# A change to a kernel

A Trainium2 kernel in Tile. Each change is traced through the code before it is run; then its result is given, and at the end why.

## The inputs

From the reference program:

~~~python
kernel_name = 'mk_gnn_ffn_d1_gnn_r8_6712c6'
~~~

The reference program's inputs, by name, type and shape:

~~~text
x: float32 [12500, 256]
src: int32 [200000]
dst: int32 [200000]
edge_weight: float32 [200000]
L0_gnn_W: float32 [256, 256]
L0_gnn_b: float32 [256]
L0_ffn_W_gat: float32 [256, 16]
L0_ffn_att_src: float32 [4, 4]
L0_ffn_att_dst: float32 [4, 4]
L0_ffn_b_gat: float32 [16]
L0_ffn_ln_gamma: float32 [16]
L0_ffn_ln_beta: float32 [16]
L0_ffn_W1: float32 [4, 256, 512]
L0_ffn_b1: float32 [4, 512]
L0_ffn_W2: float32 [4, 512, 256]
L0_ffn_b2: float32 [4, 256]
L0_ffn_edge_index: int32 [2, 131072]
~~~

## The kernel

This version passes the check below. Parts that the changes do not touch are left out, as marked.

~~~python
from contextlib import ExitStack
import concourse.bass as bass
import concourse.tile as tile
from concourse import mybir
from concourse._compat import with_exitstack
from concourse.masks import make_identity
F32 = mybir.dt.float32
I32 = mybir.dt.int32
BF = mybir.dt.bfloat16
AF = mybir.ActivationFunctionType
ALU = mybir.AluOpType
AX = mybir.AxisListType
PSUM = bass.MemoryType.PSUM
IND = bass.IndirectOffsetOnAxis
P = 128
N, D = 12500, 256
NT = 98
# ... lines 18 to 25 stand in the diff
L2 = (E2 + NPAD) // P
H, C = 4, 4
HC = H * C
ROW = HC + 2 * H
FF = 512
GT = 4
NG = (NT + GT - 1) // GT
OWN = 16384
LOW = -1.0e30
EPS = 1e-5
@with_exitstack
def gnn_gat_moe(ctx, tc, x, src, dst, edge_weight, W, b, W_gat, att_src, att_dst, b_gat, ln_gamma,
# ... lines 38 to 44 stand in the diff
    NODE = nc.dram_tensor("gat_nodes", (NPAD, ROW), F32).ap()
    RUN2 = nc.dram_tensor("gat_run", (P * L2, ROW), F32).ap()
    def rows_of(g):
        t0 = g * GT
        n = min(GT, NT - t0)
        return t0, n, min(N, (t0 + n) * P) - t0 * P
    def node_rows(table, t0, n):
        return table[t0 * P:(t0 + n) * P, :].rearrange("(t p) d -> p t d", p=P)
    def load_x(pool, g, eng):
        t0, n, rows = rows_of(g)
        full = rows // P
        xt = pool.tile([P, GT, D], F32, name="xt")
        eng.dma_start(xt[:, :full, :], node_rows(x, t0, full))
        if full < n:
            nc.vector.memset(xt[64:P, full, :], 0.0)
            eng.dma_start(xt[:TAIL, full, :], x[(t0 + full) * P:N, :])
        return xt
    def layernorm(pool, xt, n, yt):
        st = pool.tile([P, GT, 6], F32, name="st")
        mv = pool.tile([P, GT, 2], F32, name="mv")
        for i in range(n):
            nc.vector.bn_stats(st[:, i, :], xt[:, i, :])
            nc.vector.bn_aggr(mv[:, i, :], st[:, i, :])
        r = inv_sqrt(pool, mv[:, :n, 1], [P, GT], n)
        for i in range(n):
            nc.vector.tensor_scalar(yt[:, i, :], xt[:, i, :], mv[:, i, 0:1], r[:, i:i + 1],
                                    ALU.subtract, ALU.mult)
    def inv_sqrt(pool, var, shape, n):
        v = pool.tile(shape, F32, name="v_eps")
        s = pool.tile(shape, F32, name="root")
        r = pool.tile(shape, F32, name="rstd")
        nc.vector.tensor_scalar_add(v[:, :n], var, EPS)
        nc.scalar.activation(s[:, :n], v[:, :n], AF.Sqrt)
        nc.vector.reciprocal(r[:, :n], s[:, :n])
        nc.vector.tensor_mul(s[:, :n], r[:, :n], r[:, :n])
        nc.vector.tensor_mul(s[:, :n], s[:, :n], v[:, :n])
        nc.vector.tensor_scalar(s[:, :n], s[:, :n], -0.5, 1.5, ALU.mult, ALU.add)
        nc.vector.tensor_mul(r[:, :n], r[:, :n], s[:, :n])
        return r
    const = ctx.enter_context(tc.tile_pool(name="const", bufs=1))
    ident = const.tile([P, P], F32, name="ident")
    make_identity(nc, ident)
    identb = const.tile([P, P], BF, name="identb")
    nc.vector.tensor_copy(identb, ident)
    free = const.tile([P, P], F32, name="free")
    nc.gpsimd.iota(free, pattern=[[1, P]], base=0, channel_multiplier=0,
                   allow_small_or_imprecise_dtypes=True)
    freeb = const.tile([P, P], BF, name="freeb")
    nc.vector.tensor_copy(freeb, free)
    part = const.tile([P, 1], F32, name="part")
    nc.gpsimd.iota(part, pattern=[[0, 1]], base=0, channel_multiplier=1,
                   allow_small_or_imprecise_dtypes=True)
    before = const.tile([P, P], F32, name="before")
    nc.vector.tensor_scalar(before, free, part, None, ALU.is_lt)
    after = const.tile([P, P], F32, name="after")
# ... lines 100 to 143 stand in the diff
            nc.vector.tensor_copy(lo, i)
# ... lines 145 to 159 stand in the diff
            nc.vector.tensor_tensor(oh[:, :n, :], freeb[:, None, :NT].to_broadcast([P, n, NT]),
                                    hi[:, c0:c0 + n, None].to_broadcast([P, n, NT]), ALU.is_equal)
# ... lines 162 to 169 stand in the diff
            for i in range(n):
                nc.tensor.matmul(into, oh[:, i, :], ol[:, i, :], start=(c0 + i == 0),
                                 stop=(c0 + i == total - 1))
        def prefix(counts, name):
            cn = edges.tile([NT, P], F32, name="cn_" + name)
            nc.vector.tensor_copy(cn, counts)
            rs = small.tile([NT, 1], F32, name="row_sum")
            nc.vector.tensor_reduce(rs, cn, AX.X, ALU.add)
            pp = ps.tile([P, GT, P], F32, name="rows")
            nc.tensor.matmul(pp[:NT, 0, 0:1], after[:NT, :NT], rs, start=True, stop=True)
            first = small.tile([NT, 1], F32, name="first")
            nc.vector.tensor_copy(first, pp[:NT, 0, 0:1])
            inc = edges.tile([NT, P], F32, name="inc_" + name)
            nc.vector.tensor_tensor_scan(inc, ones[:NT, :], cn, first, ALU.mult, ALU.add)
            return cn, inc
        def by_node(table, into):
            pp = ps.tile([P, GT, P], F32, name="rows")
            nc.tensor.transpose(pp[:, 0, :NT], table, ident[:NT, :NT])
            nc.vector.tensor_copy(into, pp[:, 0, :NT])
        def scatter(idx, val):
            s = nc.gpsimd.indirect_dma_start(out=ORDER, out_offset=IND(ap=idx, axis=0), in_=val,
# ... lines 191 to 197 stand in the diff
            node = edges.tile([NT, P], F32, name="node")
            nc.gpsimd.iota(node, pattern=[[1, P]], base=0, channel_multiplier=P,
                           allow_small_or_imprecise_dtypes=True)
            last = edges.tile([NT, P], F32, name="last")
            nc.vector.tensor_add(last, inc, node)
            by_node(last, end2)
            own = edges.tile([NT, P], F32, name="own")
            nc.vector.tensor_sub(own, last, cn)
            own_i = edges.tile([P, NT], I32, name="own_i")
            by_node(own, own_i)
# ... lines 208 to 218 stand in the diff
                nc.tensor.transpose(pt[:, i, :], oh[:, i, :], identb)
            oht = hot.tile([NT, TB, P], F32, name="oht")
            nc.scalar.activation(oht, pt, AF.Copy)
            base = small.tile([P, TB], F32, name="base")
            inner = small.tile([P, TB], F32, name="inner")
            for q in range(0, TB, GT):
                rows = ps.tile([P, GT, P], F32, name="rows")
                for i in range(GT):
                    c = c0 + q + i
                    nc.tensor.transpose(rows[:, i, :], dst2f[:, c:c + 1].to_broadcast([P, P]), ident)
                for i in range(GT):
                    c = c0 + q + i
                    junk = small.tile([P, P], BF, name="junk")
                    nc.vector.scalar_tensor_tensor(junk, rows[:, i, :], dst2f[:, c:c + 1], before,
                                                   ALU.is_equal, ALU.mult,
                                                   accum_out=inner[:, q + i:q + i + 1])
            for i in range(TB):
                look = ps.tile([P, P], F32, name="look")
                nc.tensor.matmul(look, oht[:, i, :], state["next"], start=True, stop=True)
                if c0 + i + 1 < NC2:
                    nc.tensor.matmul(place, oh[:, i, :], ol[:, i, :], start=False, stop=False,
                                     skip_group_check=True)
                    nxt = small.tile([NT, P], F32, name="next")
                    nc.scalar.activation(nxt, place, AF.Copy)
                    state["next"] = nxt
                junk = small.tile([P, P], F32, name="junk2")
                nc.vector.scalar_tensor_tensor(junk, look, 1.0, ol[:, i, :], ALU.mult, ALU.mult,
                                               accum_out=base[:, i:i + 1])
# ... lines 247 to 278 stand in the diff
                if k == 0:
                    own_i, mark = sort_begin()
                    for t in range(NT):
                        scatter(own_i[:, t:t + 1], mark[:, t:t + 1])
                pos = sort_chunks(k * TB)
# ... lines 284 to 317 stand in the diff
        small = s2.enter_context(tc.tile_pool(name="small2", bufs=3))
        ps = s2.enter_context(tc.tile_pool(name="ps2", bufs=2, space=PSUM))
        w_in = wp.tile([P, 2, D], F32, name="w_in")
        nc.sync.dma_start(w_in, W.rearrange("(c p) i -> p c i", p=P))
        w_t = wp.tile([P, 2, D], F32, name="w_t")
        for i in range(2):
            pt = ps.tile([P, 2, P], F32, name="pt")
            for o in range(2):
                nc.tensor.transpose(pt[:, o, :], w_in[:, o, i * P:(i + 1) * P], ident)
            nc.vector.tensor_copy(w_t[:, i, :], pt.rearrange("p o q -> p (o q)"))
        b_row = wp.tile([1, D], F32, name="b_row")
        nc.sync.dma_start(b_row, b[None, :])
        wg = wp.tile([P, 2, HC], F32, name="wg")
        nc.sync.dma_start(wg, W_gat.rearrange("(c p) k -> p c k", p=P))
        att = wp.tile([P, 2, HC], F32, name="att")
        nc.sync.dma_start(att[:, 0, :], att_src.rearrange("h c -> (h c)")[None, :].to_broadcast([P, HC]))
        nc.sync.dma_start(att[:, 1, :], att_dst.rearrange("h c -> (h c)")[None, :].to_broadcast([P, HC]))
        for g in range(NG):
            t0, n, _ = rows_of(g)
# ... lines 337 to 348 stand in the diff
                for k in range(2):
                    nc.tensor.matmul(po, agt[:, k, :], w_t[:, k, :], start=(k == 0), stop=False)
                nc.tensor.matmul(po, ones[0:1, :], b_row, start=False, stop=True)
                nc.vector.tensor_add(x2[:, i, :], xt[:, i, :], po)
            nc.scalar.dma_start(node_rows(X2, t0, n), x2[:, :n, :])
            y = gp.tile([P, GT, D], F32, name="y")
            layernorm(small, x2, n, y)
            yt = gp.tile([P, 2, GT, P], F32, name="yt")
            ph = ps.tile([P, GT, HC], F32, name="ph")
            for i in range(n):
                pt = ps.tile([P, 2, P], F32, name="pt")
                for k in range(2):
                    nc.tensor.transpose(pt[:, k, :], y[:, i, k * P:(k + 1) * P], ident)
                nc.scalar.activation(yt[:, :, i, :], pt, AF.Copy)
                for k in range(2):
                    nc.tensor.matmul(ph[:, i, :], yt[:, k, i, :], wg[:, k, :], start=(k == 0),
                                     stop=(k == 1))
            nc.scalar.dma_start(YT[:, :, t0 * P:(t0 + n) * P].rearrange("k p m -> p k m"),
                                yt[:, :, :n, :].rearrange("p k t m -> p k (t m)"))
            nd = gp.tile([P, GT, ROW], F32, name="nd")
            nc.vector.tensor_copy(nd[:, :n, :HC], ph[:, :n, :])
            for k in range(2):
                pr = small.tile([P, GT, HC], F32, name="pr")
                nc.vector.tensor_mul(pr[:, :n, :], nd[:, :n, :HC],
                                     att[:, k, None, :].to_broadcast([P, n, HC]))
                nc.vector.tensor_reduce(nd[:, :n, HC + k * H:HC + (k + 1) * H],
# ... lines 375 to 380 stand in the diff
        big = s3.enter_context(tc.tile_pool(name="big", bufs=1))
        tmp = s3.enter_context(tc.tile_pool(name="tmp", bufs=2))
        ps = s3.enter_context(tc.tile_pool(name="ps3", bufs=2, space=PSUM))
        G = big.tile([P, L2, ROW], F32, name="G")
        order = big.tile([P, L2], I32, name="order")
        nc.sync.dma_start(order, ORDER.rearrange("(p l) o -> p (l o)", l=L2))
        own = big.tile([P, L2], F32, name="own2")
        nc.vector.tensor_scalar(own, order, float(OWN), None, ALU.is_ge)
        nc.vector.scalar_tensor_tensor(order, own, -float(OWN), order, ALU.mult, ALU.add)
        for t in range(L2):
            nc.gpsimd.indirect_dma_start(out=G[:, t, :], out_offset=None, in_=NODE,
                                         in_offset=IND(ap=order[:, t:t + 1], axis=0))
        keep = big.tile([P, L2], F32, name="keep2")
        nc.vector.tensor_scalar(keep, own, -1.0, 1.0, ALU.mult, ALU.add)
        through = big.tile([P, 1], F32, name="through")
        nc.vector.tensor_reduce(through, keep, AX.X, ALU.min)
        a_src, a_dst = G[:, :, HC:HC + H], G[:, :, HC + H:ROW]
        def to_rows(v, n):
            pt = ps.tile([P, P], F32, name="pt3")
            nc.tensor.transpose(pt[:n, :], v, ident)
            r = tmp.tile([P, P], F32, name="as_rows")
            nc.vector.tensor_copy(r[:n, :], pt[:n, :])
            return r
        def carried(fac, v, n, op0, op1, least):
            f, e = to_rows(fac, n), to_rows(v, n)
            r = tmp.tile([P, P + 1], F32, name="carried")
            nc.vector.memset(r[:n, 0:1], least)
            nc.vector.tensor_tensor_scan(r[:n, 1:], f[:n, :], e[:n, :], least, op0, op1)
            pt = ps.tile([P, P], F32, name="pt3")
            nc.tensor.transpose(pt[:, :n], r[:n, 0:P], ident[:n, :n])
            c = big.tile([P, n], F32, name=f"carry_{n}_{least}")
            nc.vector.tensor_copy(c, pt[:, :n])
            return c
        nc.vector.tensor_mul(a_dst, a_dst, own[:, :, None].to_broadcast([P, L2, H]))
        v4 = big.tile([P, H], F32, name="v4")
        for h in range(H):
            t = tmp.tile([P, L2], F32, name="scan")
            nc.vector.tensor_tensor_scan(t, keep, a_dst[:, :, h], 0.0, ALU.mult, ALU.add)
            nc.vector.tensor_copy(v4[:, h:h + 1], t[:, L2 - 1:L2])
        c4 = carried(through.to_broadcast([P, H]), v4, H, ALU.mult, ALU.add, 0.0)
        for h in range(H):
            nc.vector.tensor_tensor_scan(a_dst[:, :, h], keep, a_dst[:, :, h], c4[:, h:h + 1],
                                         ALU.mult, ALU.add)
        nc.vector.tensor_add(a_src, a_src, a_dst)
        nc.vector.scalar_tensor_tensor(a_src, a_src, 0.2, a_src, ALU.mult, ALU.max)
        nc.vector.tensor_scalar(own, own, LOW, None, ALU.mult)
        m = big.tile([P, H, L2 + 1], F32, name="m")
        for h in range(H):
            nc.vector.tensor_tensor_scan(m[:, h, 1:], own, a_src[:, :, h], LOW, ALU.add, ALU.max)
            nc.vector.tensor_copy(v4[:, h:h + 1], m[:, h, L2:L2 + 1])
        low = big.tile([P, 1], F32, name="low")
        nc.vector.tensor_scalar(low, through, -LOW, LOW, ALU.mult, ALU.add)
        m0 = carried(low.to_broadcast([P, H]), v4, H, ALU.add, ALU.max, LOW)
        for h in range(H):
            nc.vector.tensor_copy(m[:, h, 0:1], m0[:, h:h + 1])
            nc.vector.tensor_tensor_scan(m[:, h, 1:], own, a_src[:, :, h], m0[:, h:h + 1], ALU.add,
                                         ALU.max)
        before_m, now_m = (m[:, :, k:L2 + k].rearrange("p h l -> p l h") for k in (0, 1))
        nc.vector.tensor_sub(a_dst, before_m, now_m)
        nc.vector.tensor_scalar_min(a_dst, a_dst, 0.0)
        nc.scalar.activation(a_dst, a_dst, AF.Exp)
        nc.vector.tensor_mul(a_dst, a_dst, keep[:, :, None].to_broadcast([P, L2, H]))
        nc.vector.tensor_sub(a_src, a_src, now_m)
        nc.scalar.activation(a_src, a_src, AF.Exp)
        for h in range(H):
            hh = G[:, :, h * C:(h + 1) * C]
            nc.vector.tensor_mul(hh, hh, a_src[:, :, h:h + 1].to_broadcast([P, L2, C]))
        pd = big.tile([P, H], F32, name="pd")
        nc.vector.tensor_sub(pd, m0, m[:, :, L2])
        nc.vector.tensor_scalar_min(pd, pd, 0.0)
        nc.scalar.activation(pd, pd, AF.Exp)
        nc.vector.tensor_scalar(pd, pd, through, None, ALU.mult)
        NS = HC + H
        head = [ch // C if ch < HC else ch - HC for ch in range(NS)]
        vs = big.tile([P, NS], F32, name="vs")
        fs = big.tile([P, NS], F32, name="fs")
        for ch in range(NS):
            t = tmp.tile([P, L2], F32, name="scan")
            nc.vector.tensor_tensor_scan(t, a_dst[:, :, head[ch]], G[:, :, ch], 0.0, ALU.mult,
                                         ALU.add)
            nc.vector.tensor_copy(vs[:, ch:ch + 1], t[:, L2 - 1:L2])
            nc.vector.tensor_copy(fs[:, ch:ch + 1], pd[:, head[ch]:head[ch] + 1])
        cs = carried(fs, vs, NS, ALU.mult, ALU.add, 0.0)
        for ch in range(NS):
            nc.vector.tensor_tensor_scan(G[:, :, ch], a_dst[:, :, head[ch]], G[:, :, ch],
                                         cs[:, ch:ch + 1], ALU.mult, ALU.add)
# ... lines 467 to 469 left out
    with ExitStack() as s4:
        one = s4.enter_context(tc.tile_pool(name="one", bufs=1))
        def spread(ap, name):
            t = one.tile([P, HC], F32, name=name)
            nc.sync.dma_start(t, ap[None, :].to_broadcast([P, HC]))
            return t[:, None, :].to_broadcast([P, NT, HC])
        bg, ga, be = spread(b_gat, "bg"), spread(ln_gamma, "ga"), spread(ln_beta, "be")
        R = one.tile([P, NT, ROW], F32, name="R")
        for t in range(NT):
            nc.gpsimd.indirect_dma_start(out=R[:, t, :], out_offset=None, in_=RUN2,
                                         in_offset=IND(ap=end2[:, t:t + 1], axis=0))
# ... lines 481 to 483 left out
        ag = one.tile([P, NT, HC], F32, name="ag4")
        for h in range(H):
            s = slice(h * C, (h + 1) * C)
            nc.vector.tensor_mul(ag[:, :, s], R[:, :, s],
                                 den[:, :, h:h + 1].to_broadcast([P, NT, C]))
        nc.vector.tensor_add(ag, ag, bg)
        mu = one.tile([P, NT], F32, name="mu")
        nc.vector.tensor_reduce(mu, ag, AX.X, ALU.add)
        nc.vector.tensor_scalar(mu, mu, 1.0 / HC, None, ALU.mult)
        nc.vector.tensor_sub(ag, ag, mu[:, :, None].to_broadcast([P, NT, HC]))
        sq = one.tile([P, NT, HC], F32, name="sq")
        nc.vector.tensor_mul(sq, ag, ag)
        nc.vector.tensor_reduce(mu, sq, AX.X, ALU.add)
        nc.vector.tensor_scalar(mu, mu, 1.0 / HC, None, ALU.mult)
        r = inv_sqrt(one, mu, [P, NT], NT)
        nc.vector.tensor_mul(ag, ag, r[:, :, None].to_broadcast([P, NT, HC]))
        nc.vector.tensor_mul(ag, ag, ga)
        nc.vector.tensor_add(ag, ag, be)
        sc = one.tile([P, NT, C], F32, name="sc")
        nc.vector.tensor_reduce(sc, ag.rearrange("p t (h c) -> p t c h", c=C), AX.X, ALU.add)
        nc.vector.tensor_scalar(sc, sc, 1.0 / H, None, ALU.mult)
        rank = one.tile([P, NT, C], F32, name="rank")
        cmp = one.tile([P, NT], F32, name="cmp")
        for e in range(C):
            others = [j for j in range(C) if j != e]
            for k, j in enumerate(others):
                to = rank[:, :, e] if k == 0 else cmp
                nc.vector.tensor_tensor(to, sc[:, :, j], sc[:, :, e],
                                        ALU.is_ge if j < e else ALU.is_gt)
                if k:
                    nc.vector.tensor_add(rank[:, :, e], rank[:, :, e], cmp)
        nc.vector.tensor_scalar(rank, rank, 2.0, None, ALU.is_lt)
        top = one.tile([P, NT], F32, name="top")
        nc.vector.tensor_reduce(top, sc, AX.X, ALU.max)
        nc.vector.tensor_sub(sc, sc, top[:, :, None].to_broadcast([P, NT, C]))
        nc.scalar.activation(sc, sc, AF.Exp)
        nc.vector.tensor_mul(sc, sc, rank)
        nc.vector.tensor_reduce(top, sc, AX.X, ALU.add)
        nc.vector.reciprocal(top, top)
        nc.vector.tensor_mul(gate, sc, top[:, :, None].to_broadcast([P, NT, C]))
    with ExitStack() as s5:
        wp = s5.enter_context(tc.tile_pool(name="wp5", bufs=1))
        io = s5.enter_context(tc.tile_pool(name="io", bufs=3))
        hp = s5.enter_context(tc.tile_pool(name="hp", bufs=2))
        ps = s5.enter_context(tc.tile_pool(name="ps5", bufs=3, space=PSUM))
        NF = FF // P
        w_1 = wp.tile([P, C, 2, FF], F32, name="w_1")
        w_2 = wp.tile([P, C, NF, D], F32, name="w_2")
# ... lines 532 to 534 left out
        b_2 = wp.tile([C, D], F32, name="b_2")
# ... lines 536 to 539 left out
        pb = ps.tile([P, GT * P], F32, name="ph5")
        nc.tensor.transpose(pb[:, :C * NF], b_in, ident[:C * NF, :C * NF])
        nc.vector.tensor_copy(b_1, pb[:, :C * NF])
        for g in range(NG):
            t0, n, rows = rows_of(g)
            yt = io.tile([P, 2, GT * P], F32, name="yt5")
            nc.sync.dma_start(yt[:, :, :n * P],
                              YT[:, :, t0 * P:(t0 + n) * P].rearrange("k p m -> p k m"))
            o = io.tile([P, GT, D], F32, name="o5")
            nc.sync.dma_start(o[:, :n, :], node_rows(X2, t0, n))
            for i in range(n):
                pg = ps.tile([P, GT * P], F32, name="ph5")
                nc.tensor.transpose(pg[:C, :P], gate[:, t0 + i, :], ident)
                gt = hp.tile([C, P], F32, name="gt5")
                nc.vector.tensor_copy(gt, pg[:C, :P])
                po = ps.tile([P, D], F32, name="po5")
                nc.tensor.matmul(po, gt, b_2, start=True, stop=True)
                nc.vector.tensor_add(o[:, i, :], o[:, i, :], po)
            for e in range(C):
                hh = hp.tile([P, NF, GT * P], F32, name="hh")
                for f in range(NF):
                    ph = ps.tile([P, GT * P], F32, name="ph5")
# ... lines 562 to 566 left out
                for i in range(n):
                    po = ps.tile([P, D], F32, name="po5")
# ... lines 569 to 571 left out
                    nc.vector.scalar_tensor_tensor(o[:, i, :], po, gate[:, t0 + i, e:e + 1],
                                                   o[:, i, :], ALU.mult, ALU.add)
            full = rows // P
            nc.scalar.dma_start(node_rows(out, t0, full), o[:, :full, :])
            if full < n:
                nc.scalar.dma_start(out[(t0 + full) * P:N, :], o[:TAIL, full, :])
_INS = ["x", "src", "dst", "edge_weight", "L0_gnn_W", "L0_gnn_b", "L0_ffn_W_gat", "L0_ffn_att_src",
        "L0_ffn_att_dst", "L0_ffn_b_gat", "L0_ffn_ln_gamma", "L0_ffn_ln_beta", "L0_ffn_W1",
        "L0_ffn_b1", "L0_ffn_W2", "L0_ffn_b2", "L0_ffn_edge_index"]
def kernel(**inputs):
# ... lines 582 to 586 left out
    for name in _INS:
        a = np.ascontiguousarray(inputs[name])
        arrays[f"in_{name}"] = a
        args.append(nc.dram_tensor(f"in_{name}", a.shape, mybir.dt.from_np(a.dtype),
                                   kind="ExternalInput").ap())
    args.append(nc.dram_tensor("out_0", (N, D), F32, kind="ExternalOutput").ap())
# ... lines 593 to 596 left out
~~~

## The check

Each version is built for the chip and then run in the instruction-level simulator with its race detector on. The run must end, and the outputs must be finite and agree with the reference within bounds. A version can fail by a data race, a semaphore race, a deadlock, NaN or inf, wrong values, a read of memory that it has not written, or a refusal by the build. The simulator fills memory that was never written with NaN and refuses most reads of bytes that still belong to an earlier tile. Tile gives a tile its slot at its first write; tiles of one tag take their slots in the order in which the code first writes them, while other ready work may be reordered; a deadlock over slots is found when the kernel is built. The race detector takes semaphore waits and drains, with what follows from them, as order. Queue order serves between TensorE's matmuls and transposes, except in the row-tile case below; on another engine it does not order a compute instruction's write after an earlier compute instruction's read, whatever the distance. It also counts as data races, when nothing orders them, two engines on one PSUM bank and 32-partition quadrant, reads included; two matmuls from different row tiles of one tiling mode into one bank and quadrant; and two Pool instructions in which different Q7 cores both read or both write the same 16 partitions, the cores being counted from each operand's start partition. A wait on an engine's compute instruction covers its earlier compute instructions. Most reads of SBUF or PSUM bytes last written under another tensor's name are refused, padding included.

## Change 1, to the kernel above

~~~diff
--- before.py
+++ after.py
@@ -18,8 +18,8 @@
 NPAD = NT * P
 TAIL = N - (NT - 1) * P
 E = 200000
-L = 1563
-EPAD = P * L
+GQ = 4
+NQ = (E + GQ * P - 1) // (GQ * P)
 TB = 8
 E2 = 131072
 NC2 = E2 // P
@@ -38,7 +38,6 @@
                 ln_beta, W1, b1, W2, b2, edge_index, out):
     nc = tc.nc
     Z = nc.dram_tensor("z_rows", (NPAD, D), F32).ap()
-    RUN = nc.dram_tensor("run_rows", (EPAD + 1, D), F32).ap()
     ORDER = nc.dram_tensor("gat_order", (P * L2, 1), I32).ap()
     X2 = nc.dram_tensor("x2_rows", (NPAD, D), F32).ap()
     YT = nc.dram_tensor("y_t", (2, P, NPAD), F32).ap()
@@ -100,44 +99,101 @@
     nc.vector.tensor_scalar(after, free, part, None, ALU.is_gt)
     ones = const.tile([P, P], F32, name="ones")
     nc.vector.memset(ones, 1.0)
-    zero = const.tile([P, D], F32, name="zero")
-    nc.vector.memset(zero, 0.0)
-    end1 = const.tile([P, NT], I32, name="end1")
     end2 = const.tile([P, NT], I32, name="end2")
-    nc.scalar.dma_start(RUN[EPAD:EPAD + 1, :], zero[0:1, :])
+    wide = tc.alloc_tile_pool(name="wide", bufs=1)
+    acc_x = wide.tile([P, NT + 1, D], F32, name="acc_x")
+    nc.gpsimd.memset(acc_x, 0.0)
     with ExitStack() as s1:
         edges = s1.enter_context(tc.tile_pool(name="edges", bufs=1))
-        xp = s1.enter_context(tc.tile_pool(name="xp", bufs=3))
-        gat = s1.enter_context(tc.tile_pool(name="gathered", bufs=12))
-        wpool = s1.enter_context(tc.tile_pool(name="weighed", bufs=4))
-        run = s1.enter_context(tc.tile_pool(name="run", bufs=3))
-        hot = s1.enter_context(tc.tile_pool(name="hot", bufs=2))
         small = s1.enter_context(tc.tile_pool(name="small", bufs=2))
+        s0 = s1.enter_context(ExitStack())
+        prep = s0.enter_context(tc.tile_pool(name="prep", bufs=1))
+        xp = s0.enter_context(tc.tile_pool(name="xp", bufs=3))
         acc = s1.enter_context(tc.tile_pool(name="acc", bufs=1, space=PSUM))
         ps = s1.enter_context(tc.tile_pool(name="ps", bufs=2, space=PSUM))
-        def edge_load(ap, dt, fill, name):
-            t = edges.tile([P, L], dt, name=name)
-            nc.vector.memset(t[96:P, :], fill)
-            full = ap[0:(P - 1) * L].rearrange("(p l) -> p l", l=L)
-            nc.sync.dma_start(t[0:112, :], full[0:112, :])
-            nc.sync.dma_start(t[112:P - 1, :], full[112:P - 1, :])
-            nc.sync.dma_start(t[P - 1:P, 0:E - (P - 1) * L], ap[(P - 1) * L:E][None, :])
-            return t
-        src1 = edge_load(src, I32, 0, "src1")
-        dst1 = edge_load(dst, I32, 2 * OWN, "dst1")
-        w1 = edge_load(edge_weight, F32, 0.0, "w1")
+        full = E // P // P
+        rest = E // P - full * P
+        left = E % P
+        def chunk_load(ap, dt, pool, name):
+            t = prep.tile([P, full + 1, P], dt, name="chunk_rows")
+            nc.vector.memset(t[:, full, :], 0)
+            nc.sync.dma_start(t[:, :full, :],
+                              ap[0:full * P * P].rearrange("(k r e) -> r k e", r=P, e=P))
+            at = full * P * P
+            nc.sync.dma_start(t[:rest, full, :],
+                              ap[at:at + rest * P].rearrange("(r e) -> r e", e=P))
+            nc.sync.dma_start(t[rest:rest + 1, full, 0:left], ap[at + rest * P:E][None, :])
+            if dt != F32:
+                f = prep.tile([P, full + 1, P], F32, name="chunk_rows_f")
+                nc.vector.tensor_copy(f, t)
+                t = f
+            turned = pool.tile([P, (full + 1) * P], F32, name=name)
+            for k0 in range(0, full + 1, GT):
+                n = min(GT, full + 1 - k0)
+                pp = ps.tile([P, GT, P], F32, name="rows")
+                for k in range(n):
+                    nc.tensor.transpose(pp[:, k, :], t[:, k0 + k, :], ident)
+                nc.scalar.activation(turned[:, k0 * P:(k0 + n) * P],
+                                     pp[:, :n, :].rearrange("p k e -> p (k e)"), AF.Copy)
+            return turned
+        src_f = chunk_load(src, I32, prep, "src_f")
+        src1 = edges.tile([P, NQ * GQ], I32, name="src1")
+        nc.vector.tensor_copy(src1, src_f[:, :NQ * GQ])
+        dst_f = chunk_load(dst, I32, prep, "dst_f")[:, :NQ * GQ]
+        w1 = chunk_load(edge_weight, F32, edges, "w1")[:, :NQ * GQ]
         src2 = edges.tile([P, NC2], I32, name="src2")
-        dst2 = edges.tile([P, NC2], I32, name="dst2")
-        nc.sync.dma_start(dst2, edge_index[1].rearrange("(p c) -> p c", c=NC2))
         nc.sync.dma_start(src2, edge_index[0].rearrange("(p c) -> p c", c=NC2))
         for g in range(NG):
             t0, n, _ = rows_of(g)
             xt = load_x(xp, g, nc.sync)
-            zt = xp.tile([P, GT, D], F32, name="zt")
-            layernorm(small, xt, n, zt)
-            nc.scalar.dma_start(node_rows(Z, t0, n), zt[:, :n, :])
+            layernorm(small, xt, n, xt)
+            nc.scalar.dma_start(node_rows(Z, t0, n), xt[:, :n, :])
+        pb = ps.tile([P, NQ], F32, name="look")
+        by_group = dst_f.rearrange("p (q j) -> p q j", j=GQ)
+        nc.tensor.matmul(pb, ones[0:1, :], by_group[0:1, :, 0], start=True, stop=True)
+        first_f = prep.tile([P, NQ], F32, name="first_f")
+        nc.vector.tensor_copy(first_f, pb)
+        ahead = edges.tile([P, NQ, GQ], F32, name="ahead")
+        nc.vector.tensor_sub(ahead, by_group, first_f[:, :, None].to_broadcast([P, NQ, GQ]))
+        wq = edges.tile([P, NQ, GQ], F32, name="wq")
+        nc.vector.scalar_tensor_tensor(wq, ahead, float(P), w1.rearrange("p (q j) -> p q j", j=GQ),
+                                       ALU.is_lt, ALU.mult)
+        as_int = prep.tile([P, NQ * GQ], I32, name="chunk_rows_f")
+        nc.vector.tensor_copy(as_int, dst_f)
+        nc.vector.tensor_scalar(as_int, as_int, P - 1, None, ALU.bitwise_and)
+        lo_q = edges.tile([P, NQ * GQ], F32, name="lo_q")
+        nc.vector.tensor_copy(lo_q, as_int)
+        tile0 = edges.tile([P, NQ + 1], I32, name="tile0")
+        nc.vector.tensor_copy(tile0[:, :NQ], first_f)
+        within = prep.tile([P, NQ], F32, name="within")
+        nc.vector.tensor_scalar(as_int[:, :NQ], tile0[:, :NQ], P - 1, None, ALU.bitwise_and)
+        nc.vector.tensor_copy(within, as_int[:, :NQ])
+        nc.vector.tensor_scalar(tile0[:, :NQ], tile0[:, :NQ], 7, None, ALU.logical_shift_right)
+        in0 = edges.tile([P, NQ], F32, name="in0")
+        nc.vector.tensor_scalar(in0, within, part, None, ALU.is_le)
+        in1 = edges.tile([P, NQ], F32, name="in1")
+        nc.vector.tensor_scalar(in1, within, part, None, ALU.is_gt)
+        reach = prep.tile([P, NQ], F32, name="reach")
+        nc.vector.tensor_reduce(reach, ahead, AX.X, ALU.max)
+        more_f = prep.tile([P, 4], F32, name="more_f")
+        nc.vector.memset(more_f, 0.0)
+        for k in range(0, NQ, P):
+            n = min(P, NQ - k)
+            pp = ps.tile([P, GT, P], F32, name="rows")
+            nc.tensor.transpose(pp[:n, 0, :], reach[:, k:k + n], ident)
+            nc.vector.tensor_reduce(more_f[:n, k // P:k // P + 1], pp[:n, 0, :], AX.X, ALU.max)
+        more_row = prep.tile([1, 5 * P], F32, name="more_row")
+        nc.vector.memset(more_row, 0.0)
+        for k in range(4):
+            pp = ps.tile([P, GT, P], F32, name="rows")
+            nc.tensor.transpose(pp[0:1, 0, :], more_f[:, k:k + 1], ident)
+            nc.vector.tensor_copy(more_row[:, k * P:(k + 1) * P], pp[0:1, 0, :])
+        nc.vector.tensor_reduce(more_row[:, 4 * P:4 * P + 1], more_row[:, :4 * P], AX.X, ALU.max)
+        more = edges.tile([1, 5 * P], I32, name="more")
+        nc.vector.tensor_copy(more, more_row)
+        nc.vector.tensor_scalar(more, more, 7, None, ALU.logical_shift_right)
         def split(d, n, name):
-            i = edges.tile([P, n], I32, name="split_" + name)
+            i = prep.tile([P, n], I32, name="chunk_rows_f")
             lo = edges.tile([P, n], BF, name="lo_" + name)
             hi = edges.tile([P, n], BF, name="hi_" + name)
             nc.vector.tensor_scalar(i, d, P - 1, None, ALU.bitwise_and)
@@ -145,15 +201,14 @@
             nc.vector.tensor_scalar(i, d, 7, None, ALU.logical_shift_right)
             nc.vector.tensor_copy(hi, i)
             return lo, hi
-        keep = edges.tile([P, L], F32, name="keep")
-        nc.vector.memset(keep[:, 0:1], 0.0)
-        nc.vector.tensor_tensor(keep[:, 1:L], dst1[:, 1:L], dst1[:, 0:L - 1], ALU.is_equal)
-        dst1f = edges.tile([P, L], F32, name="dst1f")
-        nc.vector.tensor_copy(dst1f, dst1)
+        dst2 = prep.tile([P, NC2], I32, name="chunk_rows")
+        nc.sync.dma_start(dst2, edge_index[1].rearrange("(p c) -> p c", c=NC2))
         dst2f = edges.tile([P, NC2], F32, name="dst2f")
         nc.vector.tensor_copy(dst2f, dst2)
         lo2, hi2 = split(dst2, NC2, "2")
-        lo1, hi1 = split(dst1, L, "1")
+        s0.close()
+        hot = s1.enter_context(tc.tile_pool(name="hot", bufs=2))
+        gat = s1.enter_context(tc.tile_pool(name="gathered", bufs=16))
         def one_hots(lo, hi, c0, n):
             oh = hot.tile([P, TB, NT], BF, name="oh_hi")
             ol = hot.tile([P, TB, P], BF, name="oh_lo")
@@ -162,8 +217,7 @@
             nc.vector.tensor_tensor(ol[:, :n, :], freeb[:, None, :].to_broadcast([P, n, P]),
                                     lo[:, c0:c0 + n, None].to_broadcast([P, n, P]), ALU.is_equal)
             return oh, ol
-        count1 = acc.tile([NT, P], F32, name="count1")
-        count2 = acc.tile([NT, P], F32, name="count2")
+        count2 = acc.tile([NT, P], F32, name="place")
         def count(into, lo, hi, c0, total):
             n = min(TB, total - c0)
             oh, ol = one_hots(lo, hi, c0, n)
@@ -191,7 +245,6 @@
                                              in_offset=None)
             tc.declare_no_dep(s.ins, group="order", reason="each writes its own places")
             tc.add_to_no_dep_group("order", s.ins)
-        place = acc.tile([NT, P], F32, name="place")
         state = {}
         def sort_begin():
             cn, inc = prefix(count2, "2")
@@ -208,11 +261,13 @@
             mark = edges.tile([P, NT], I32, name="mark")
             nc.gpsimd.iota(mark, pattern=[[P, NT]], base=OWN, channel_multiplier=1)
             nc.vector.tensor_scalar_add(own, own, 1.0)
+            place = state["place"] = acc.tile([NT, P], F32, name="place")
             nc.tensor.matmul(place, ident[:NT, :NT], own, start=True, stop=False,
                              skip_group_check=True)
             state["next"] = own
             return own_i, mark
         def sort_chunks(c0):
+            place = state["place"]
             oh, ol = one_hots(lo2, hi2, c0, TB)
             pt = ps.tile([NT, TB, P], BF, name="oh_t", bufs=1)
             for i in range(TB):
@@ -247,32 +302,40 @@
             pos = small.tile([P, TB], I32, name="pos", bufs=4)
             nc.vector.tensor_add(pos, base, inner)
             return pos
-        nblk = (L + TB - 1) // TB
         n2 = NC2 // TB
-        half = n2 // 2
+        half = NQ // 4
         todo = {}
         for k in range(n2):
             todo.setdefault(k * half // n2, []).append(("count2", k))
-            todo.setdefault(half + k * (nblk - half) // n2, []).append(("sort", k))
-        prev = zero
-        for bk in range(nblk):
-            t0 = bk * TB
-            n = min(TB, L - t0)
-            rt = run.tile([P, TB, D], F32, name="rt")
-            for j in range(n):
-                t = t0 + j
+            todo.setdefault(half + k * (NQ - half) // n2, []).append(("sort", k))
+        def window(q, idx, lo, w, chunks):
+            win = ps.tile([P, D], F32, name="win")
+            for j in chunks:
                 gt = gat.tile([P, D], F32, name="gt")
                 nc.gpsimd.indirect_dma_start(out=gt, out_offset=None, in_=Z,
-                                             in_offset=IND(ap=src1[:, t:t + 1], axis=0))
-                wt = wpool.tile([P, D], F32, name="wt")
-                nc.scalar.activation(wt, gt, AF.Copy, scale=w1[:, t:t + 1])
-                nc.vector.scalar_tensor_tensor(rt[:, j, :], prev, keep[:, t:t + 1], wt, ALU.mult,
-                                               ALU.add)
-                prev = rt[:, j, :]
-            nc.sync.dma_start(RUN[:EPAD, :].rearrange("(p l) d -> p l d", l=L)[:, t0:t0 + n, :],
-                              rt[:, :n, :])
-            count(count1, lo1, hi1, t0, L)
-            for what, k in todo.get(bk, []):
+                                             in_offset=IND(ap=idx[:, j:j + 1], axis=0))
+                oh = hot.tile([P, P], F32, name="oh_w", bufs=6)
+                nc.vector.tensor_scalar(oh, free, lo[:, j:j + 1], w[:, j:j + 1], ALU.is_equal,
+                                        ALU.mult)
+                nc.tensor.matmul(win, oh, gt, start=(j == chunks[0]), stop=(j == chunks[-1]))
+            return win
+        def add_window(at, win, m0, m1):
+            for k, m in ((0, m0), (1, m1)):
+                to = acc_x[:, bass.ds(at + k, 1), :].rearrange("p o d -> p (o d)")
+                nc.vector.scalar_tensor_tensor(to, win, m, to, ALU.mult, ALU.add)
+        BOUND = "a node is below N, and the nodes of a window at most the last edge's"
+        at = ()
+        for q in range(NQ):
+            if q % 4 == 0:
+                n = min(4, NQ - q)
+                _, at = nc.values_load_multi_w_load_instructions(
+                    tile0[0:1, q:q + n], engines=(mybir.EngineType.DVE,), min_val=0, max_val=NT - 1,
+                    skip_runtime_bounds_check_because=BOUND)
+            c0 = q * GQ
+            win = window(q, src1, lo_q, wq.rearrange("p q j -> p (q j)"),
+                         [c for c in range(c0, c0 + GQ) if c * P < E])
+            add_window(at[q % 4], win, in0[:, q:q + 1], in1[:, q:q + 1])
+            for what, k in todo.get(q, []):
                 if what == "count2":
                     count(count2, lo2, hi2, k * TB, NC2)
                     continue
@@ -284,34 +347,39 @@
                 for i in range(TB):
                     c = k * TB + i
                     scatter(pos[:, i:i + 1], src2[:, c:c + 1])
-        rows = ps.tile([P, GT, P], F32, name="rows")
-        nc.tensor.transpose(rows[:, 0, :], dst1f[:, 0:1].to_broadcast([P, P]), ident)
-        same = small.tile([P, P], F32, name="same")
-        nc.vector.scalar_tensor_tensor(same, rows[:, 0, :], dst1f[:, L - 1:L], after, ALU.is_equal,
-                                       ALU.mult)
-        carry = ps.tile([P, D], F32, name="look")
-        nc.tensor.matmul(carry, same, prev, start=True, stop=True)
-        junk = edges.tile([P, L], BF, name="junk_l")
-        length = small.tile([P, 1], F32, name="length")
-        nc.vector.tensor_scalar(junk, dst1f, dst1f[:, 0:1], None, ALU.is_equal, ALU.add,
-                                accum_out=length)
-        at = small.tile([P, 1], F32, name="at")
-        nc.vector.tensor_scalar(at, part, float(L), -1.0, ALU.mult, ALU.add)
-        at_i = small.tile([P, 1], I32, name="at_i")
-        nc.vector.tensor_add(at_i, at, length)
-        head = small.tile([P, D], F32, name="head")
-        nc.gpsimd.indirect_dma_start(out=head, out_offset=None, in_=RUN,
-                                     in_offset=IND(ap=at_i, axis=0))
-        nc.vector.tensor_add(head, head, carry)
-        nc.gpsimd.indirect_dma_start(out=RUN, out_offset=IND(ap=at_i, axis=0), in_=head,
-                                     in_offset=None)
-        cn, inc = prefix(count1, "1")
-        some = small.tile([NT, P], F32, name="some")
-        nc.vector.tensor_scalar(some, cn, 0.0, None, ALU.is_gt)
-        nc.vector.tensor_scalar_add(inc, inc, -1.0 - EPAD)
-        nc.vector.tensor_mul(inc, inc, some)
-        nc.vector.tensor_scalar_add(inc, inc, float(EPAD))
-        by_node(inc, end1)
+        further = nc.values_load(more[0:1, 4 * P:4 * P + 1], min_val=0, max_val=NT,
+                                 skip_runtime_bounds_check_because=BOUND)
+        with tc.If(further > 0):
+            shift = edges.tile([P, 1], F32, name="shift")
+            idx4 = edges.tile([P, GQ], I32, name="idx4")
+            lo4 = edges.tile([P, GQ], F32, name="lo4")
+            w4 = edges.tile([P, GQ], F32, name="w4")
+            ahead4 = edges.tile([P, GQ], F32, name="ahead4")
+            below4 = edges.tile([P, GQ], F32, name="below4")
+            m01 = edges.tile([P, 2], F32, name="m01")
+            with tc.For_i(0, NQ, 1) as q:
+                nc.vector.memset(shift, 0.0)
+                n = nc.values_load(more[0:1, bass.ds(q, 1)], min_val=0, max_val=NT,
+                                   skip_runtime_bounds_check_because=BOUND)
+                with tc.For_i(0, n, 1) as j:
+                    nc.vector.tensor_scalar_add(shift, shift, float(P))
+                    nc.vector.tensor_copy(idx4, src1[:, bass.ds(q * GQ, GQ)])
+                    nc.vector.tensor_copy(lo4, lo_q[:, bass.ds(q * GQ, GQ)])
+                    nc.vector.tensor_copy(w4, w1[:, bass.ds(q * GQ, GQ)])
+                    nc.vector.tensor_copy(ahead4, ahead.rearrange("p q j -> p (q j)")[
+                        :, bass.ds(q * GQ, GQ)])
+                    nc.vector.tensor_scalar(ahead4, ahead4, shift, None, ALU.subtract)
+                    nc.vector.tensor_scalar(below4, ahead4, float(P), None, ALU.is_lt)
+                    nc.vector.scalar_tensor_tensor(below4, ahead4, 0.0, below4, ALU.is_ge, ALU.mult)
+                    nc.vector.tensor_mul(w4, w4, below4)
+                    nc.vector.tensor_copy(m01[:, 0:1], in0[:, bass.ds(q, 1)])
+                    nc.vector.tensor_copy(m01[:, 1:2], in1[:, bass.ds(q, 1)])
+                    win = window(q, idx4, lo4, w4, range(GQ))
+                    a = nc.values_load(tile0[0:1, bass.ds(q, 1)], engines=(mybir.EngineType.DVE,),
+                                       min_val=0, max_val=NT - 1,
+                                       skip_runtime_bounds_check_because=BOUND)
+                    a = nc.s_assert_within(a + j + 1, 0, NT - 1, skip_runtime_bounds_check_because=BOUND)
+                    add_window(a, win, m01[:, 0:1], m01[:, 1:2])
     with ExitStack() as s2:
         wp = s2.enter_context(tc.tile_pool(name="wp", bufs=1))
         gp = s2.enter_context(tc.tile_pool(name="gp", bufs=3))
@@ -337,12 +405,9 @@
             xt = load_x(gp, g, nc.sync)
             x2 = gp.tile([P, GT, D], F32, name="x2")
             for i in range(n):
-                ag = gp.tile([P, D], F32, name="ag", bufs=8)
-                nc.gpsimd.indirect_dma_start(out=ag, out_offset=None, in_=RUN,
-                                             in_offset=IND(ap=end1[:, t0 + i:t0 + i + 1], axis=0))
                 pt = ps.tile([P, 2, P], F32, name="pt")
                 for k in range(2):
-                    nc.tensor.transpose(pt[:, k, :], ag[:, k * P:(k + 1) * P], ident)
+                    nc.tensor.transpose(pt[:, k, :], acc_x[:, t0 + i, k * P:(k + 1) * P], ident)
                 agt = gp.tile([P, 2, P], F32, name="agt")
                 nc.scalar.activation(agt, pt, AF.Copy)
                 po = ps.tile([P, D], F32, name="po")
@@ -375,6 +440,7 @@
                                         pr[:, :n, :].rearrange("p t (h c) -> p t h c", c=C), AX.X,
                                         ALU.add)
             nc.scalar.dma_start(node_rows(NODE, t0, n), nd[:, :n, :])
+    wide.release()
     gates = ctx.enter_context(tc.tile_pool(name="gates", bufs=1))
     gate = gates.tile([P, NT, C], F32, name="gate")
     with ExitStack() as s3:
~~~

### Trace

1. The hunks, in order.
- Constants: `GQ = 4`, `NQ = (200000+511)//512 = 391`; `L`, `EPAD` and the DRAM tensor `RUN` go.
- Setup: new `acc_x` [128, 99, 256] fp32 in pool `wide`; pools `prep` and `xp` under `s0`; `chunk_load`; in-place layernorm; new tables `first_f`, `ahead`, `wq`, `lo_q`, `tile0`, `in0`, `in1`, `more`.
- `dst2` takes tag `chunk_rows`, the `i` of `split` takes `chunk_rows_f`; `s0.close()`, then `hot` and `gathered` open.
- `count2` and `place` share tag `place` in `acc` (bufs 1).
- Main loop: `window` (PSUM tag `win`, `gt`, `oh_w`) and `add_window` at a register offset.
- The carry block gives way to `tc.If` with two nested `For_i`.
- s2 transposes `acc_x` directly; `wide.release()` follows.

2. `chunk_load` shapes. E//P = 1562, `full` = 12, `rest` = 26, `left` = 64; 196608 + 3328 + 64 = 200000. The memset covers `t[:, 12, :]` and the DMAs overwrite part of it, so every byte of `t` is written. After the transposes column c = 128k + r holds edge 128c + p on partition p. 1564 ≤ 1664 columns are read. Padding has src 0, dst 0, weight 0. Indices below 2^24 survive fp32.

3. Does a shared tag form a slot cycle? `chunk_rows` (bufs 1): src's `t` is released after its cast, dst's after its cast, the weights' after their transposes, then `dst2`. `chunk_rows_f`: src `f`, dst `f`, `as_int`, `i`, each read only by instructions written before the next one's first write. `as_int` reads `dst_f`, a separate tag. `count2` is last read by `tensor_copy(cn, counts)` in `prefix`, before the matmul that first writes `place`. `count2` jobs fall at q = k·97//128 ≤ 96, sort jobs from q = 97. No cycle.

4. PSUM banks. `acc` holds one tag: 1 bank. In `ps`: `rows` 2048 B × 2, `look` max(391×4 = 1564, 512) B × 2, `oh_t` 8×128×2 = 2048 B × 1, `win` 1024 B × 2. Total 1+2+2+1+2 = 8 of 8. The matmul into `pb` has 391 ≤ 512 columns.

5. SBUF with `s0` open, bytes per partition. `acc_x` 101376; `const` about 2470 plus `end2` 416. `edges`: src1 6272, w1 6656, src2 4096, ahead, wq, lo_q 18816, tile0, in0, in1 4704, more 2560, dst2f 4096, lo and hi 4096, five [NT,P] tables and two index tiles about 2900: about 54300. `prep`: four of 6656, three of 1568, 2560, 32: 33920. `xp` 12288. `small` about 4000. Sum about 208800 against 208 KiB = 212992, the figure of the Trainium skill, "SBUF — State Buffer": about 4 KiB spare. After `s0.close()` 46208 return; `hot` takes 3136+4096+8192+3072 and `gathered` 16384, 34880 in all. In s2: `acc_x` + `wp` about 5400 + `gp` about 53000 + `small2` stays near 165 KB. It fits, narrowly in the first phase.

6. Pool order. `s0` is entered before `acc` and `ps`, but those are PSUM; in SBUF `prep` and `xp` are the last opened and the first closed. `wide` opens after `const`, and s1 and s2 are closed at `wide.release()`. `dst_f`, `first_f` and `dst2` have no reader after the close.

7. In-place layernorm: `tensor_scalar(xt[:, i], xt[:, i], ...)` overlaps exactly, element for element, after `bn_stats` has read; the store to `Z` follows as a tracked read. For g = 24, n = 2 and the tail tile is memset from partition 64 and loaded to `TAIL` = 84.

8. Window arithmetic. `first_f[:, q]` is dst of edge 512q. With `ahead` in [0, 128) the values dst & 127 are distinct, so `win[m]` sums the edges with lo = m. A node with lo ≥ `within` lies in tile `tile0`, else in the next: `in0` = within ≤ p, `in1` = within > p. Example: first = 300, tile0 = 2, within = 44; dst 320 has lo 64, tile 2; dst 390 has lo 6, tile 3. The largest index is 97 + 1 = 98 < 99. This rests on sorted `dst`, which the removed `keep` scan also needed; the inputs' generator is left out. For q = 390 the chunks are 1560..1562; padding has negative `ahead` and weight 0, and adds nothing.

9. Is the `If` taken? At the mean of 16 edges per node 512 edges span about 32 nodes, so likely `reach` >> 7 is 0 and `further` is 0. `more_f` and `more_row` are memset before partial writes (last block n = 7). The maximum of `reach` over the partitions is ≥ 0 since partition 0 of column 0 has ahead 0. The body must still build; when taken, j shifts `ahead` by 128(j+1) and adds at tile0 + j + 1, which is consistent. `win`, `gt` and `oh_w` reuse tags already sized.

10. Order on `acc_x`. The GpSimd memset writes it whole; `add_window` reads and writes it on VectorE at `bass.ds(at + k, 1)`, consecutive instructions possibly on one row across groups. The Trainium skill, "VectorE: DVE Perf Modes", says a same-engine read after write needs a semaphore; all accesses go through the pool tile outside any critical section, so Tile records them. Each has one PSUM input, `win`, with `m` a pointer scalar; all operands start at partition 0. `win` is read by VectorE alone, after the last matmul.

11. Register loads. `values_load_multi` reads `tile0[0:1, q:q+n]`, at most column 390, written by the shift; column 391 is never read. Four values per load on VectorE, 98 loads; each is used only by `add_window`, chained through `acc_x`. The loads depend only on `tile0`, so they are ready early; how many registers are live together is decided inside the builder, which is not printed.

12. Operand legality. The bitwise instructions keep int32 in and out (`as_int`, `tile0`, `more`). `window` multiplies fp32 `oh` [128 edges, 128] by fp32 `gt` [128, 256], `start` on the first chunk of a bank of its own. ScalarE alone reads `pp` in `chunk_load`. The removed carry block used only Tile-made waits on `RUN`, which no longer exists; s2's transposes now wait on the writers of `acc_x`.

13. No printed line shows a certain fault. The remaining risks are refusals at build: about 4 KiB of SBUF margin, all 8 banks in use, register use by the early loads, and tags shared between the unrolled code and the nested loops. The riskiest new access is the read-modify-write of `acc_x` at a register offset; `nc.gpsimd.memset(acc_x, 0.0)` and the `NT + 1` rows close its initial value and bounds. The forecast is a pass.

Verdict before the run: it passes the check (chance of passing: 62 in 100).

### Result

The version passed the check. It also gave the right result on a Trainium2 chip.

## Why change 1 passed

A near version read memory that it had not written, or went out of bounds:

~~~text
RuntimeError: Attempt to read data for sbuf tensor more_row_900 (id: 187) accessed memory that's partially uninitialized
~~~

From that version to this one:

~~~diff
--- before.py
+++ after.py
@@ -184,4 +184,5 @@
             nc.vector.tensor_reduce(more_f[:n, k // P:k // P + 1], pp[:n, 0, :], AX.X, ALU.max)
         more_row = prep.tile([1, 5 * P], F32, name="more_row")
+        nc.vector.memset(more_row, 0.0)
         for k in range(4):
             pp = ps.tile([P, GT, P], F32, name="rows")
~~~

The tightest place was `more_row`, a [1, 640] tile written in parts and read whole. The four copies `more_row[:, k * P:(k + 1) * P]` fill columns 0 to 511, and the reduce into `more_row[:, 4 * P:4 * P + 1]` fills column 512. `nc.vector.tensor_copy(more, more_row)` then reads all 640 columns. Columns 513 to 639, 127 of them, have one writer: `nc.vector.memset(more_row, 0.0)`.

The near version lacks only that line. Its message names `more_row_900` as "partially uninitialized" but not the reading instruction. That is likely the whole-tile copy, since the reduce reads only columns 0 to 511.

The rule comes from the check and the message: in most reads, every byte that an instruction reads must first be written under that tensor's name, whether or not the value is used later. Here it is not used: the loads from `more` take column 512 and columns below 391. The near version would therefore likely do no harm on a chip (not run).

Other memsets also close unwritten gaps, among them those of `more_f` (last block of 7 partitions) and `t[:, full, :]`. `nc.gpsimd.memset(acc_x, 0.0)` seeds the read-modify-write in `add_window`.

The trace in hindsight. Step 9 decided it: "`more_f` and `more_row` are memset before partial writes", without counting columns 513 to 639.

Step 5 miscounts. "`const` about 2470" is 3104. Tables and index tiles "about 2900" are 2560 + 832 = 3392. "`small` about 4000" is 3392. The seven `If` tiles (224) were omitted. The printed tiles sum to 209408, not "about 208800", leaving about 3,400 bytes of about 212,800. Step 11's "Four values per load" holds for 97 of the 98 loads; the last takes three (391 = 97·4 + 3).

Sorted `dst` (step 8) and "`further` is 0" (step 9) rested on inputs not printed; no run shows whether the `If` body executed.

The result settles the build doubts: SBUF margin, 8 banks, registers, tags shared with the nested loops.

To carry over. When a new tile is allocated wider than the slices that fill it and is then copied or cast whole, list the columns and partitions that each writer covers and compare them with the reader's access pattern. Any gap needs a writer under that tile's name, or a read narrowed to the written part, even if its values are never used.
